# A change to a kernel

A Trainium2 kernel in Tile for eight cores. Each change is traced through the code before it is run; then its result is given, and at the end why.

## The inputs

From the reference program:

~~~python
kernel_name = 'mk_decoder_postln_d1_seqx_r4_24ba00'
~~~

The reference program's inputs, by name, type and shape, before any split over the cores:

~~~text
x: bfloat16 [8, 256, 256]
ctx_1024: bfloat16 [8, 256, 256]
L0_attn_W_kv: bfloat16 [256, 64]
L0_attn_g_kv: bfloat16 [64]
L0_attn_W_kdec: bfloat16 [64, 256]
L0_attn_W_vdec: bfloat16 [64, 256]
L0_attn_W_q: bfloat16 [256, 128]
L0_attn_W_qdec: bfloat16 [128, 256]
L0_attn_W_krope: bfloat16 [256, 512]
L0_attn_W_qrope: bfloat16 [128, 512]
L0_attn_W_o: bfloat16 [256, 256]
L0_xattn_W: bfloat16 [256, 256]
L0_xattn_b: bfloat16 [256]
L0_ffn_Wg: bfloat16 [256, 8]
L0_ffn_bg: bfloat16 [8]
L0_ffn_W1: bfloat16 [8, 256, 1024]
L0_ffn_b1: bfloat16 [8, 1024]
L0_ffn_W2: bfloat16 [8, 1024, 256]
L0_ffn_b2: bfloat16 [8, 256]
~~~

## The kernel

This version passes the check below.

~~~python
import numpy as np
import ml_dtypes
import concourse.bass as bass
import concourse.tile as tile
from concourse import mybir
BF = mybir.dt.bfloat16
F32 = mybir.dt.float32
F16 = mybir.dt.float16
I32 = mybir.dt.int32
U32 = mybir.dt.uint32
AF = mybir.ActivationFunctionType
OP = mybir.AluOpType
AX = mybir.AxisListType
ET = mybir.EngineType
CORES = ("core_a", "core_b", "hbm")
def input_shard_spec():
    return {"x": (CORES, None, None), "ctx_1024": (CORES, None, None)}
def _tables():
    inv = 1.0 / 10000.0 ** (np.arange(0, 32, 2, dtype=np.float32) / 32)
    fr = np.outer(np.arange(256, dtype=np.float32), inv)
    cos = np.cos(np.concatenate([fr, fr], -1)).T
    sin = np.sin(np.concatenate([fr, fr], -1)).T.copy()
    sin[:16] *= -1
    cos, sin = np.tile(cos, (4, 1)), np.tile(sin, (4, 1))
    rope = np.concatenate([cos, sin], 1).reshape(128, 2, 2, 128).transpose(0, 2, 1, 3).reshape(128, 512)
    par = (np.arange(128) // 16) % 2
    msk = np.stack([1 - par, par], 1).astype(np.float32)
    return [m.astype(ml_dtypes.bfloat16) for m in (rope, msk)]
def kernel(tc, ins, outs):
    nc = tc.nc
    PE, ACT, DVE, POOL, SP = nc.tensor, nc.scalar, nc.vector, nc.gpsimd, nc.sync
    ctx_ = []
    def open_(g):
        p = g.__enter__()
        ctx_.append(g)
        return p
    sb = open_(tc.sbuf_pool(name="sb", bufs=1))
    wk = open_(tc.sbuf_pool(name="wk", bufs=3))
    pb = open_(tc.psum_pool(name="pb", bufs=2))
    po = open_(tc.psum_pool(name="po", bufs=3))
    pj = open_(tc.psum_pool(name="pj", bufs=1))
    def big(dt=F32):
        return pb.tile([128, 2, 512] if dt == F32 else [128, 2, 1024], dt, tag="big", name="big")
    def small(dt=F32):
        return po.tile([128, 512] if dt == F32 else [128, 1024], dt, tag="small", name="small")
    c_rope, c_misc = [nc.inline_tensor(m, name="ctab%d" % i) for i, m in enumerate(_tables())]
    def load(eng, name, shape, src):
        t = sb.tile(shape, BF, name=name)
        eng.dma_start(out=t[:], in_=src)
        return t
    def kp(w):
        return ins[w].rearrange("(k p) n -> p k n", p=128)
    sched = tc.manual_schedule()
    sched.__enter__()
    ACT.preload_act_table_set("natural_log_exp_and_others")
    wz = sb.tile([128, 512], BF, name="wz")
    DVE.memset(wz[:], 0.0)
    onest = sb.tile([128, 128], BF, name="onest")
    DVE.memset(onest[:], 1.0)
    identt = sb.tile([128, 128], BF, name="identt")
    maskt = sb.tile([128, 128], BF, name="maskt")
    lowert = sb.tile([128, 128], BF, name="lowert")
    ident, lower, ones = identt[:], lowert[:], onest[:]
    POOL.affine_select(ident, ones, [[-1, 128]], OP.is_equal, 0.0, base=0, channel_multiplier=1)
    POOL.affine_select(maskt[:], wz[:, 0:128], [[1, 128]], OP.is_ge, -1e30, base=0, channel_multiplier=-1)
    x_sb = load(SP, "x_sb", [128, 2, 256], ins["x"][0].rearrange("(t p) d -> p t d", p=128))
    wkv = sb.tile([128, 2, 128], BF, name="wkv")
    DVE.memset(wkv[:], 0.0)
    SP.dma_start(out=wkv[:, :, 0:64], in_=kp("L0_attn_W_kv"))
    wq = load(SP, "wq", [128, 2, 128], kp("L0_attn_W_q"))
    wqr = load(SP, "wqr", [128, 1, 512], kp("L0_attn_W_qrope"))
    wkr = load(SP, "wkr", [128, 2, 512], kp("L0_attn_W_krope"))
    wqd = load(POOL, "wqd", [128, 256], ins["L0_attn_W_qdec"][:, :])
    wkd = load(POOL, "wkd", [64, 256], ins["L0_attn_W_kdec"][:, :])
    gkv = sb.tile([128, 1], BF, name="gkv")
    DVE.memset(gkv[:], 0.0)
    POOL.dma_start(out=gkv[0:64, :], in_=ins["L0_attn_g_kv"].rearrange("(p o) -> p o", o=1))
    wqdP = sb.tile([128, 16, 32], BF, name="wqdP")
    wkdP = sb.tile([128, 16, 32], BF, name="wkdP")
    DVE.memset(wqdP[:], 0.0)
    DVE.memset(wkdP[:], 0.0)
    POOL.tensor_copy(wqdP[:, :, 0:16], wqd[:].rearrange("p (h i) -> p h i", i=16))
    POOL.tensor_copy(wkdP[0:64, :, 0:16], wkd[:].rearrange("p (h i) -> p h i", i=16))
    misc = load(POOL, "misc", [128, 2], c_misc[:, :])
    xb = load(POOL, "xb", [128, 256], ins["L0_xattn_b"][:].partition_broadcast(128))
    b2 = load(POOL, "b2", [8, 256], ins["L0_ffn_b2"][:, :])
    wg = load(POOL, "wg", [128, 2, 8], kp("L0_ffn_Wg"))
    bg = load(POOL, "bg", [128, 8], ins["L0_ffn_bg"][:].partition_broadcast(128))
    b1 = sb.tile([128, 128], BF, name="b1")
    DVE.memset(b1[:], 0.0)
    POOL.dma_start(out=b1[0:64, :], in_=ins["L0_ffn_b1"].rearrange("e (j f) -> (e j) f", f=128))
    rope = load(SP, "rope", [128, 2, 2, 128], c_rope.rearrange("p (t c n) -> p t c n", t=2, c=2))
    wvd = sb.tile([128, 256], BF, name="wvd")
    DVE.memset(wvd[:], 0.0)
    SP.dma_start(out=wvd[0:64, :], in_=ins["L0_attn_W_vdec"][:, :])
    c_sb = load(SP, "c_sb", [128, 2, 256], ins["ctx_1024"][0].rearrange("(t p) d -> p t d", p=128))
    wo = load(SP, "wo", [128, 2, 256], kp("L0_attn_W_o"))
    xw = load(SP, "xw", [128, 2, 256], kp("L0_xattn_W"))
    epsk = sb.tile([128, 1], F32, name="epsk")
    DVE.memset(epsk[:], 1e-6)
    epsl = sb.tile([128, 1], F32, name="epsl")
    DVE.memset(epsl[:], 1e-5)
    vaug = sb.tile([128, 2, 16, 17], BF, name="vaug")
    DVE.memset(vaug[:, :, :, 16:17], 1.0)
    caug = sb.tile([128, 2, 16, 17], BF, name="caug")
    DVE.memset(caug[:, :, :, 16:17], 1.0)
    w1 = sb.tile([128, 8, 2, 1024], BF, name="w1")
    w2 = sb.tile([128, 8, 8, 256], BF, name="w2")
    for e in range(8):
        SP.dma_start(out=w1[:, e], in_=ins["L0_ffn_W1"][e].rearrange("(k p) f -> p k f", p=128))
        SP.dma_start(out=w2[:, e], in_=ins["L0_ffn_W2"][e].rearrange("(j p) d -> p j d", p=128))
    def transposed(dst_of, src, evac):
        ps = small(BF)
        for k in range(2):
            PE.transpose(ps[:, k * 128:k * 128 + 128], src[:, k * 128:k * 128 + 128], ident)
        evac(dst_of, ps[:, 0:256].rearrange("p (k n) -> p k n", k=2))
    def vcopy(d, s):
        DVE.tensor_copy(d, s)
    def acopy(d, s):
        ACT.copy(d, s)
    xT = sb.tile([128, 2, 256], BF, name="xT")
    junkp = pj.tile([128, 512], F32, name="junkp")
    def fill(n, w=512):
        for _ in range(n):
            PE.matmul(junkp[:, 0:w], wz[:, 0:128], wz[:, 0:w], start=True, stop=True)
    fill(5)
    transposed(xT[:, :, 0:128], x_sb[:, 0], acopy)
    transposed(xT[:, :, 128:256], x_sb[:, 1], vcopy)
    def rot(w, k, name):
        r = sb.tile([128, k, 512], BF, name=name)
        wv = w[:].rearrange("p k (h s i) -> p (k h) s i", s=2, i=16)
        rv = r[:].rearrange("p k (h s i) -> p (k h) s i", s=2, i=16)
        DVE.tensor_copy(rv[:, :, 0, :], wv[:, :, 1, :])
        DVE.tensor_copy(rv[:, :, 1, :], wv[:, :, 0, :])
        return r
    fill(1)
    pkt = big()
    pk = pkt[:, 0, 0:256]
    for k in range(2):
        PE.matmul(pk, wkv[:, k], xT[:, k], start=(k == 0), stop=(k == 1))
    pq = small()
    for k in range(2):
        PE.matmul(pq[:, 0:256], wq[:, k], xT[:, k], start=(k == 0), stop=(k == 1))
    sq = sb.tile([128, 256], BF, name="sq")
    ACT.activation(sq[:], pk, AF.Square)
    qcT = sb.tile([128, 256], BF, name="qcT")
    wqrR = rot(wqr, 1, "wqrR")
    DVE.tensor_copy(qcT[:], pq[:, 0:256])
    wkrR = rot(wkr, 2, "wkrR")
    pm = big()
    PE.matmul(pm[:, 0, 0:256], ones, sq[:], start=True, stop=True)
    fill(1)
    lnr = sb.tile([128, 256], F32, name="lnr")
    ACT.activation(lnr[:], pm[:, 0, 0:256], AF.Ln, bias=epsk[:], scale=1.0 / 64)
    rinv = sb.tile([128, 256], F32, name="rinv")
    ACT.activation(rinv[:], lnr[:], AF.Exp, scale=-0.5)
    kvT = sb.tile([128, 256], BF, name="kvT")
    SC1 = float(1.0 / np.sqrt(48.0))
    qkR = [sb.tile([128, 4, 2, 128], BF, name="qkR%d" % t) for t in range(2)]
    qkC = [sb.tile([128, 4, 2, 128], BF, name="qkC%d" % t) for t in range(2)]
    def unit_mm(t, g):
        ts = slice(t * 128, t * 128 + 128)
        gs = slice(g * 128, g * 128 + 128)
        ps = small()
        for i in range(2):
            for k in range(2):
                PE.matmul(ps[:, i * 256 + 128:i * 256 + 256], (wkrR if i else wkr)[:, k, gs], xT[:, k, ts],
                          start=(k == 0), stop=(k == 1))
        for i in range(2):
            PE.matmul(ps[:, i * 256:i * 256 + 128], (wqrR if i else wqr)[:, 0, gs], qcT[:, ts], start=True, stop=True)
        return ps
    def unit_raw(ps):
        raw = wk.tile([128, 512], BF, name="roperaw")
        ACT.copy(raw[:], ps[:])
        return raw
    def unit_rope(t, g, raw, via_act):
        if via_act:
            raw = unit_raw(raw)
        tmp = wk.tile([128, 512], BF, name="ropetmp")
        DVE.tensor_tensor(tmp[:].rearrange("p (c a n) -> p c a n", c=2, a=2), raw[:].rearrange("p (c a n) -> p c a n", c=2, a=2),
                          rope[:, t].unsqueeze(2).to_broadcast([128, 2, 2, 128]), OP.mult)
        return lambda: DVE.tensor_tensor(qkR[t][:, g].rearrange("p a n -> p (a n)"), tmp[:, 0:256], tmp[:, 256:512], OP.add)
    def unit(t, g, via_act):
        return unit_rope(t, g, unit_mm(t, g), via_act)
    def content(t, gp):
        ts = slice(t * 128, t * 128 + 128)
        pc = small()
        for gi in range(2):
            g = 2 * gp + gi
            o = pc[:, gi * 256:gi * 256 + 256]
            PE.matmul(o[:, 0:128], wqdP[:, 4 * g:4 * g + 4, :].rearrange("p h i -> p (h i)"), qcT[:, ts], start=True, stop=True)
            PE.matmul(o[:, 128:256], wkdP[:, 4 * g:4 * g + 4, :].rearrange("p h i -> p (h i)"), kvT[:, ts], start=True, stop=True)
        ACT.copy(qkC[t][:, 2 * gp:2 * gp + 2].rearrange("p b c n -> p (b c n)"), pc[:])
    def values(t):
        pv = small()
        PE.matmul(pv[:, 0:256], kvT[:, t * 128:t * 128 + 128], wvd[:], start=True, stop=True)
        ACT.copy(vaug[:, t, :, 0:16], pv[:, 0:256].rearrange("p (h i) -> p h i", i=16))
    def self_scores(t, todo):
        w = 128 * (t + 1) * len(todo[0][1])
        tiles = [big() for _ in todo]
        for ps, (rp, gps) in zip(tiles, todo):
            nm = 128 * len(gps)
            for ri in range(2):
                PE.matmul(ps[:, ri, 0:nm], ident, maskt[:].unsqueeze(1).to_broadcast([128, len(gps), 128]), start=True, stop=False)
        gps = todo[0][1]
        for kb in range(t, -1, -1):
            for gi, g in enumerate(gps):
                c0 = (gi + len(gps) * (kb != t)) * 128
                for src, first in ((qkC, True), (qkR, False)):
                    for ps, (rp, _) in zip(tiles, todo):
                        for ri in range(2):
                            r = 32 * (2 * rp + ri)
                            PE.matmul(ps[:, ri, c0:c0 + 128], src[kb][r:r + 32, g, 1, :], src[t][r:r + 32, g, 0, :],
                                      start=first and kb != t, stop=not first and (kb != t or gi == len(gps) - 1))
        res = []
        for ps, (rp, gps) in zip(tiles, todo):
            P = wk.tile([128, 2, w], BF, name="P%d" % t, bufs=4)
            ACT.activation(P[:], ps[:, :, 0:w], AF.Exp, scale=SC1)
            res.append((rp, gps, P))
        return res
    def self_av(t, o, rp, gps, P):
        nb = t + 1
        for ri in range(2):
            for gi, g in enumerate(gps):
                h = 4 * g + 2 * rp + ri
                for kb in range(nb):
                    c0 = (gi + len(gps) * (kb != t)) * 128
                    PE.matmul(o[:, h * 17:h * 17 + 17], P[:, ri, c0:c0 + 128], vaug[:, kb, h, :], start=(kb == 0), stop=(kb == nb - 1))
    rec = sb.tile([128, 4, 16], F32, name="rec")
    x1b = sb.tile([128, 2, 256], BF, name="x1b")
    x1T = sb.tile([128, 2, 256], BF, name="x1T")
    x2b = sb.tile([128, 2, 256], BF, name="x2b")
    x2T = sb.tile([128, 2, 256], BF, name="x2T")
    def ln_stats(z):
        st = wk.tile([128, 6], F32, name="st")
        DVE.bn_stats(st[:], z)
        mv = wk.tile([128, 2], F32, name="mv")
        DVE.bn_aggr(mv[:], st[:])
        return mv
    def ln_rstd(mv):
        rs = wk.tile([128, 1], F32, name="rs")
        ACT.activation(rs[:], mv[:, 1:2], AF.Ln, bias=epsl[:], scale=1.0)
        rs2 = wk.tile([128, 1], F32, name="rs2")
        ACT.activation(rs2[:], rs[:], AF.Exp, scale=-0.5)
        return rs2
    def ln_apply(out, z, mv, rs2):
        DVE.tensor_scalar(out, z, mv[:, 0:1], rs2[:], OP.subtract, OP.mult)
    def post(t, which, o):
        w, res, dst, dstT = ((wo, x_sb, x1b, x1T), (xwT, x1b, x2b, x2T))[which]
        ov = o[:, 0:272].rearrange("p (h i) -> p h i", i=17)
        rc = rec[:, 2 * which + t, :]
        DVE.reciprocal(rc.unsqueeze(2), ov[:, :, 16:17])
        att = wk.tile([128, 256], BF, name="att")
        DVE.tensor_tensor(att[:].rearrange("p (h i) -> p h i", i=16), ov[:, :, 0:16],
                          rc.unsqueeze(2).to_broadcast([128, 16, 16]), OP.mult)
        yield
        attT = wk.tile([128, 2, 128], BF, name="attT")
        transposed(attT[:], att[:], vcopy)
        yield
        pz = small()
        PE.matmul(pz[:, 0:256], ident, res[:, t], start=True, stop=False)
        if which:
            PE.matmul(pz[:, 0:256], ident, xb[:], start=False, stop=False)
        for k in range(2):
            PE.matmul(pz[:, 0:256], attT[:, k], w[:, k], start=False, stop=(k == 1))
        mv = ln_stats(pz[:, 0:256])
        yield
        rs2 = ln_rstd(mv)
        ln_apply(dst[:, t], pz[:, 0:256], mv, rs2)
        yield
        transposed(dstT[:, :, t * 128:t * 128 + 128], dst[:, t], vcopy)
        yield
    def x_scores(t, g, rp):
        ps = big()
        for par in range(2):
            for kb in range(2):
                c0 = (par * 2 + kb) * 128
                for ri in range(2):
                    r = 32 * (2 * rp + ri)
                    PE.matmul(ps[:, ri, c0:c0 + 128], ctxM[par][r:r + 32, g, kb * 128:kb * 128 + 128],
                              x1T[r:r + 32, g, t * 128:t * 128 + 128], start=True, stop=True)
        P = wk.tile([128, 2, 512], BF, name="Px", bufs=4)
        ACT.activation(P[:], ps[:], AF.Exp, scale=0.25)
        return P
    def x_av(t, o, g, rp, P):
        for ri in range(2):
            for par in range(2):
                h = 8 * g + 2 * (2 * rp + ri) + par
                for kb in range(2):
                    c0 = (par * 2 + kb) * 128
                    PE.matmul(o[:, h * 17:h * 17 + 17], P[:, ri, c0:c0 + 128], caug[:, kb, h, :], start=(kb == 0), stop=(kb == 1))
    ctxM = [sb.tile([128, 2, 256], BF, name="ctxM%d" % i) for i in range(2)]
    pm32 = sb.tile([128, 2], F32, name="pm32")
    xwT = sb.tile([128, 2, 256], BF, name="xwT")
    b2T = sb.tile([128, 2, 8], F32, name="b2T")
    ctxT = sb.tile([128, 2, 256], BF, name="ctxT")
    def prep_ctx():
        POOL.tensor_copy(pm32[:], misc[:])
        for t in range(2):
            transposed(ctxT[:, :, t * 128:t * 128 + 128], c_sb[:, t], vcopy)
        for i in range(2):
            POOL.tensor_scalar(ctxM[i][:], ctxT[:], pm32[:, i:i + 1], None, OP.mult)
    def prep_misc():
        for t in range(2):
            transposed(xwT[:, :, t * 128:t * 128 + 128], xw[:, t], vcopy)
        pbt = small(BF)
        for k in range(2):
            PE.transpose(pbt[:, k * 8:k * 8 + 8], b2[:, k * 128:k * 128 + 128], ident[0:8, 0:8])
        DVE.tensor_copy(b2T[:], pbt[:, 0:16].rearrange("p (k e) -> p k e", k=2))
    G01, G23 = (0, 1), (2, 3)
    jobs = [(g, rp) for g in range(2) for rp in range(2)]
    P0, P1, X0, X1 = [], [], [], []
    def s0(*todo):
        P0.extend(self_scores(0, todo))
    def s1(rp, gps):
        P1.extend(self_scores(1, [(rp, gps)]))
    def xs(t, i):
        (X0, X1)[t].append(jobs[i] + (x_scores(t, *jobs[i]),))
    DVE.scalar_tensor_tensor(kvT[:], pk, gkv[:, 0:1], rinv[:], OP.mult, OP.mult)
    a0 = unit(0, 0, False)
    a1 = unit(0, 1, True)
    a0(), a1()
    content(0, 0)
    a0 = unit(0, 2, False)
    a1 = unit(0, 3, True)
    a0(), a1()
    s0((0, G01), (1, G01))
    a0 = unit(1, 0, False)
    psu = unit_mm(1, 1)
    content(0, 1)
    a1 = unit_rope(1, 1, psu, True)
    a0(), a1()
    content(1, 0)
    s0((0, G23), (1, G23))
    values(0)
    a0 = unit(1, 2, False)
    psu = unit_mm(1, 3)
    a0()
    raw = unit_raw(psu)
    s1(0, G01)
    POOL.tensor_copy(caug[:, :, :, 0:16], c_sb[:].rearrange("p t (h i) -> p t h i", i=16))
    o0 = small()
    for a in P0:
        self_av(0, o0, *a)
    p00 = post(0, 0, o0)
    next(p00)
    unit_rope(1, 3, raw, False)()
    s1(1, G01)
    values(1)
    content(1, 1)
    next(p00)
    prep_ctx()
    s1(0, G23)
    next(p00)
    o1 = small()
    self_av(1, o1, *P1[0])
    next(p00)
    s1(1, G23)
    self_av(1, o1, *P1[1])
    fill(1)
    next(p00)
    self_av(1, o1, *P1[2])
    self_av(1, o1, *P1[3])
    xs(0, 0)
    p01 = post(1, 0, o1)
    next(p01)
    xs(0, 1)
    next(p01)
    prep_misc()
    xs(0, 2)
    next(p01)
    q0 = small()
    x_av(0, q0, *X0[0])
    next(p01)
    xs(0, 3)
    x_av(0, q0, *X0[1])
    fill(1)
    next(p01)
    x_av(0, q0, *X0[2])
    xs(1, 0)
    x_av(0, q0, *X0[3])
    p10 = post(0, 1, q0)
    next(p10)
    xs(1, 1)
    fill(1)
    xs(1, 2)
    next(p10)
    q1 = small()
    x_av(1, q1, *X1[0])
    xs(1, 3)
    x_av(1, q1, *X1[1])
    next(p10)
    x_av(1, q1, *X1[2])
    fill(1)
    x_av(1, q1, *X1[3])
    p11 = post(1, 1, q1)
    next(p11)
    next(p10)
    fill(1)
    next(p11)
    next(p10)
    next(p11)
    fill(2)
    next(p11)
    fill(2)
    next(p11)
    POOL.affine_select(lower, ones, [[1, 128]], OP.is_gt, 0.0, base=0, channel_multiplier=-1)
    iota5 = sb.tile([128, 512], F16, name="iota5")
    POOL.iota(iota5[:], [[1, 512]], base=0, channel_multiplier=0, allow_small_or_imprecise_dtypes=True)
    iota8 = sb.tile([128, 8], F32, name="iota8")
    POOL.iota(iota8[:], [[1, 8]], base=0, channel_multiplier=0, allow_small_or_imprecise_dtypes=True)
    xg = sb.tile([128, 2, 768], BF, name="xg")
    POOL.memset(xg[:, :, 512:768], 0.0)
    ye = [sb.tile([128, 2, 256], BF, name="ye%d" % i) for i in range(2)]
    for y in ye:
        POOL.memset(y[:], 0.0)
    sched.__exit__(None, None, None)
    def layernorm(z, out):
        mv = ln_stats(z)
        ln_apply(out, z, mv, ln_rstd(mv))
    pg = small()
    for t in range(2):
        for k in range(2):
            PE.matmul(pg[:, t * 8:t * 8 + 8], x2T[:, k, t * 128:t * 128 + 128], wg[:, k], start=(k == 0), stop=(k == 1))
    lg = sb.tile([128, 2, 8], F32, name="lg")
    DVE.tensor_tensor(lg[:], pg[:, 0:16].rearrange("p (t e) -> p t e", t=2),
                      bg[:].unsqueeze(1).to_broadcast([128, 2, 8]), OP.add)
    mx = sb.tile([128, 2, 8], F32, name="mx")
    ix = sb.tile([128, 2, 8], U32, name="ix")
    for t in range(2):
        DVE.max(mx[:, t], lg[:, t])
        DVE.max_index(ix[:, t], mx[:, t], lg[:, t])
    ixf = sb.tile([128, 2, 2, 1], F32, name="ixf")
    DVE.tensor_copy(ixf[:], ix[:, :, 0:2].unsqueeze(3))
    oh = sb.tile([128, 4, 2, 8], BF, name="oh")
    ixb = ixf[:].rearrange("p t r o -> p (t r) o").to_broadcast([128, 4, 8])
    i8b = iota8[:].unsqueeze(1).to_broadcast([128, 4, 8])
    DVE.tensor_tensor(oh[:, :, 0], i8b, ixb, OP.is_equal)
    DVE.tensor_tensor(oh[:, :, 1], i8b, ixb, OP.is_gt)
    pr = small()
    for i in range(4):
        PE.matmul(pr[:, 0:16], ones, oh[:, i].rearrange("p a e -> p (a e)"), start=(i == 0), stop=(i == 3))
    for i in range(2):
        PE.matmul(pr[:, 16:24], lower, oh[:, i, 0], start=(i == 0), stop=(i == 1))
    for i in range(4):
        PE.matmul(pr[:, 24:32], ones if i < 2 else lower, oh[:, i, 0], start=(i == 0), stop=(i == 3))
    cnt = sb.tile([128, 16], F32, name="cnt")
    DVE.tensor_copy(cnt[:], pr[:, 0:16])
    cnti = sb.tile([1, 16], I32, name="cnti")
    DVE.tensor_scalar(cnti[:, 0:8], cnt[0:1, 0:8], 1.0, None, OP.max)
    DVE.tensor_copy(cnti[:, 8:16], cnt[0:1, 8:16])
    pos = sb.tile([128, 2, 8], F32, name="pos")
    DVE.tensor_tensor(pos[:], pr[:, 16:32].rearrange("p (t e) -> p t e", t=2),
                      cnt[:, 8:16].unsqueeze(1).to_broadcast([128, 2, 8]), OP.add)
    psel = sb.tile([128, 2, 2, 8], F32, name="psel")
    for t in range(2):
        DVE.tensor_tensor(psel[:, t], oh[:, 2 * t:2 * t + 2, 0, :], pos[:, t].unsqueeze(1).to_broadcast([128, 2, 8]), OP.mult)
    pp = sb.tile([128, 2, 2], F32, name="pp")
    DVE.tensor_reduce(pp[:], psel[:], AX.X, OP.add)
    dl = sb.tile([128, 2], F32, name="dl")
    DVE.tensor_tensor(dl[:], mx[:, :, 1], mx[:, :, 0], OP.subtract)
    wts = sb.tile([128, 2, 2], F32, name="wts")
    ee = sb.tile([128, 2], F32, name="ee")
    ACT.activation(ee[:], dl[:], AF.Exp)
    junk = sb.tile([128, 2], F32, name="junk")
    ACT.activation(junk[:], ee[:], AF.Gelu)
    e1 = sb.tile([128, 2], F32, name="e1")
    DVE.tensor_scalar(e1[:], ee[:], 1.0, None, OP.add)
    DVE.reciprocal(wts[:, 0], e1[:])
    DVE.tensor_tensor(wts[:, 1], wts[:, 0], ee[:], OP.mult)
    G = sb.tile([128, 2, 512], BF, name="G")
    T = sb.tile([128, 2, 512], BF, name="T")
    for t in range(2):
        a0 = wk.tile([128, 512], BF, name="a0")
        DVE.tensor_scalar(a0[:], iota5[:], pp[:, t, 0:1], None, OP.is_equal)
        DVE.scalar_tensor_tensor(G[:, t], iota5[:], pp[:, t, 1:2], a0[:], OP.is_equal, OP.add)
    px = big()
    for k in range(2):
        for t in range(2):
            PE.matmul(px[:, k], x2b[:, t, k * 128:k * 128 + 128], G[:, t], start=(t == 0), stop=(t == 1))
    DVE.tensor_copy(xg[:, 0, 0:512], px[:, 0])
    ACT.copy(xg[:, 1, 0:512], px[:, 1])
    engs = [ET.PE, ET.Activation, ET.DVE]
    _, nreg = nc.values_load_multi_w_load_instructions(
        cnti[0:1, 0:8], engines=engs, min_val=1, max_val=256,
        skip_runtime_bounds_check_because="counts of tokens per expert")
    _, oreg = nc.values_load_multi_w_load_instructions(
        cnti[0:1, 8:16], engines=[ET.DVE], min_val=0, max_val=512,
        skip_runtime_bounds_check_because="prefix sums of counts")
    yT = sb.tile([128, 2, 768], BF, name="yT")
    hT = [sb.tile([128, 8, 256], BF, name="hT%d" % i) for i in range(2)]
    def mm1(e):
        n = nreg[e]
        s0, s1, s2 = (PE.shape_register(3 * e + i) for i in range(3))
        PE.move_shape([s0, s1, s2], [[(1, n)], [(0, n), (1, 2)], [(1, n), (256, 2)]])
        xe = xes[e]
        sa = ACT.shape_register(e)
        ACT.move_shape([sa], [[(1, n), (256, 4)]])
        for jh in range(2):
            ps = big()
            pv = ps[:].rearrange("p b (j n) -> p (b j) n", n=256)
            for b in range(2):
                c0 = e * 8 + jh * 4 + b * 2
                rhs = ident[:, c0:c0 + 2].unsqueeze(2).to_broadcast([128, 2, 256])
                PE.matmul(pv[:, 2 * b:2 * b + 2, :].shape_from_register(s2), b1[:], rhs.shape_from_register(s1),
                          start=True, stop=False)
                for jj in range(2):
                    j = jh * 4 + b * 2 + jj
                    for k in range(2):
                        PE.matmul(pv[:, 2 * b + jj, :].shape_from_register(s0), w1[:, e, k, j * 128:j * 128 + 128],
                                  xe[:, k, :].shape_from_register(s0),
                                  start=False, stop=(k == 1 and jj == 1))
            ACT.activation(hT[e % 2][:, jh * 4:jh * 4 + 4, :].shape_from_register(sa),
                           pv.shape_from_register(sa), AF.Gelu)
    def mm2(e):
        s0 = PE.shape_register(3 * e)
        sd = DVE.shape_register(e)
        DVE.move_shape([sd], [[(1, nreg[e])]])
        ps = small()
        for dt in range(2):
            for j in range(8):
                PE.matmul(ps[:, dt * 256:dt * 256 + 256].shape_from_register(s0), w2[:, e, j, dt * 128:dt * 128 + 128],
                          hT[e % 2][:, j, :].shape_from_register(s0), start=(j == 0), stop=(j == 7))
        for dt in range(2):
            DVE.tensor_scalar(ye[e % 2][:, dt, :].shape_from_register(sd),
                              ps[:, dt * 256:dt * 256 + 256].shape_from_register(sd),
                              b2T[:, dt, e:e + 1], None, OP.add)
        DVE.tensor_copy(yT[:, :, bass.ds(oreg[e], 256)], ye[e % 2][:])
    xes = [sb.tile([128, 2, 256], BF, name="xe%d" % e) for e in range(8)]
    with tc.manual_schedule(engines={ET.PE, ET.Activation, ET.DVE}):
        for e in range(8):
            DVE.tensor_copy(xes[e][:], xg[:, :, bass.ds(oreg[e], 256)])
        for t in range(2):
            t0 = wk.tile([128, 512], BF, name="t0")
            t1 = wk.tile([128, 512], BF, name="t1")
            DVE.tensor_scalar(t0[:], iota5[:], pp[:, t, 0:1], wts[:, 0, t:t + 1], OP.is_equal, OP.mult)
            DVE.tensor_scalar(t1[:], iota5[:], pp[:, t, 1:2], wts[:, 1, t:t + 1], OP.is_equal, OP.mult)
            DVE.tensor_tensor(T[:, t], t0[:], t1[:], OP.add)
        mm1(0)
        TT = sb.tile([128, 4, 256], BF, name="TT")
        for s in range(4):
            pt = small(BF)
            for t in range(2):
                PE.transpose(pt[:, t * 128:t * 128 + 128], T[:, t, s * 128:s * 128 + 128], ident)
            DVE.tensor_copy(TT[:, s], pt[:, 0:256])
        for e in range(1, 8):
            mm1(e)
            mm2(e - 1)
        mm2(7)
        ACT.preload_act_table_set("natural_log_exp_and_others")
    ys = sb.tile([128, 4, 256], BF, name="ys")
    py = big(BF)
    for s in range(4):
        for dt in range(2):
            PE.transpose(py[:, 0, s * 256 + dt * 128:s * 256 + dt * 128 + 128], yT[:, dt, s * 128:s * 128 + 128], ident)
    DVE.tensor_copy(ys[:], py[:, 0].rearrange("p (s n) -> p s n", s=4))
    mine = [sb.tile([128, 256], BF, name="mine%d" % t) for t in range(2)]
    every = [sb.tile([128, 8, 256], BF, name="every%d" % t) for t in range(2)]
    with tc.collective(replica_groups=[list(range(8))], shared_outs=[e[:] for e in every], sems=2) as cc:
        recv = cc.sems
        for t in range(2):
            pz = small()
            PE.matmul(pz[:, 0:256], ident, x2b[:, t], start=True, stop=False)
            for s in range(4):
                PE.matmul(pz[:, 0:256], TT[:, s, t * 128:t * 128 + 128], ys[:, s], start=False, stop=(s == 3))
            layernorm(pz[:, 0:256], mine[t][:])
            cc.remote_dma_broadcast_einops(every[t][:], mine[t][:], remote_sem=recv[t], repeat="R p f -> S p R f")
        for t in range(2):
            cc.wait_inc(recv[t], 16, acquire=[every[t][:]])
            SP.dma_start(out=outs[0].rearrange("b (t p) d -> t p b d", p=128)[t], in_=every[t][:])
    for g in reversed(ctx_):
        g.__exit__(None, None, None)
~~~

## The check

Each version is built for the chip and then run in the instruction-level simulator with its race detector on. The run must end, and the outputs must be finite and agree with the reference within bounds. A version can fail by a data race, a semaphore race, a deadlock, NaN or inf, wrong values, a read of memory that it has not written, or a refusal by the build. The simulator fills memory that was never written with NaN and refuses most reads of bytes that still belong to an earlier tile. Tile gives a tile its slot at its first write; tiles of one tag take their slots in the order in which the code first writes them, while other ready work may be reordered; a deadlock over slots is found when the kernel is built. The race detector takes semaphore waits and drains, with what follows from them, as order. Queue order serves between TensorE's matmuls and transposes, except in the row-tile case below; on another engine it does not order a compute instruction's write after an earlier compute instruction's read, whatever the distance. It also counts as data races, when nothing orders them, two engines on one PSUM bank and 32-partition quadrant, reads included; two matmuls from different row tiles of one tiling mode into one bank and quadrant; and two Pool instructions in which different Q7 cores both read or both write the same 16 partitions, the cores being counted from each operand's start partition. A wait on an engine's compute instruction covers its earlier compute instructions. Most reads of SBUF or PSUM bytes last written under another tensor's name are refused, padding included.

## Change 1, to the kernel above

~~~diff
--- before.py
+++ after.py
@@ -85,7 +85,7 @@
     xb = load(POOL, "xb", [128, 256], ins["L0_xattn_b"][:].partition_broadcast(128))
     b2 = load(POOL, "b2", [8, 256], ins["L0_ffn_b2"][:, :])
     wg = load(POOL, "wg", [128, 2, 8], kp("L0_ffn_Wg"))
-    bg = load(POOL, "bg", [128, 8], ins["L0_ffn_bg"][:].partition_broadcast(128))
+    bg = load(POOL, "bg", [1, 8], ins["L0_ffn_bg"].rearrange("(o n) -> o n", o=1))
     b1 = sb.tile([128, 128], BF, name="b1")
     DVE.memset(b1[:], 0.0)
     POOL.dma_start(out=b1[0:64, :], in_=ins["L0_ffn_b1"].rearrange("e (j f) -> (e j) f", f=128))
@@ -307,6 +307,27 @@
         for k in range(2):
             PE.transpose(pbt[:, k * 8:k * 8 + 8], b2[:, k * 128:k * 128 + 128], ident[0:8, 0:8])
         DVE.tensor_copy(b2T[:], pbt[:, 0:16].rearrange("p (k e) -> p k e", k=2))
+    iota5 = sb.tile([128, 512], F16, name="iota5")
+    iota8 = sb.tile([128, 8], F32, name="iota8")
+    mx = sb.tile([128, 2, 8], F32, name="mx")
+    ix = sb.tile([128, 2, 8], U32, name="ix")
+    oh = sb.tile([128, 2, 2, 2, 8], BF, name="oh")
+    ohs = sb.tile([128, 2, 2, 8], BF, name="ohs")
+    eg0 = sb.tile([128, 8], BF, name="eg0")
+    def route(t):
+        pg = small()
+        for k in range(2):
+            PE.matmul(pg[:, 0:8], x2T[:, k, t * 128:t * 128 + 128], wg[:, k], start=(k == 0), stop=False)
+        PE.matmul(pg[:, 0:8], ones[0:1, :], bg[:], start=False, stop=True)
+        DVE.max(mx[:, t], pg[:, 0:8])
+        DVE.max_index(ix[:, t], mx[:, t], pg[:, 0:8])
+        ixb = ix[:, t, 0:2].unsqueeze(2).to_broadcast([128, 2, 8])
+        i8b = iota8[:].unsqueeze(1).to_broadcast([128, 2, 8])
+        DVE.tensor_tensor(oh[:, t, 0], i8b, ixb, OP.is_equal)
+        DVE.tensor_tensor(oh[:, t, 1], i8b, ixb, OP.is_gt)
+        DVE.tensor_tensor(ohs[:, t], oh[:, t, :, 0], oh[:, t, :, 1], OP.add)
+        if t == 0:
+            DVE.tensor_tensor(eg0[:], ohs[:, 0, 0], ohs[:, 0, 1], OP.add)
     G01, G23 = (0, 1), (2, 3)
     jobs = [(g, rp) for g in range(2) for rp in range(2)]
     P0, P1, X0, X1 = [], [], [], []
@@ -400,100 +421,88 @@
     next(p11)
     next(p10)
     next(p11)
+    route(0)
     fill(2)
     next(p11)
     fill(2)
     next(p11)
+    route(1)
     POOL.affine_select(lower, ones, [[1, 128]], OP.is_gt, 0.0, base=0, channel_multiplier=-1)
-    iota5 = sb.tile([128, 512], F16, name="iota5")
     POOL.iota(iota5[:], [[1, 512]], base=0, channel_multiplier=0, allow_small_or_imprecise_dtypes=True)
-    iota8 = sb.tile([128, 8], F32, name="iota8")
     POOL.iota(iota8[:], [[1, 8]], base=0, channel_multiplier=0, allow_small_or_imprecise_dtypes=True)
-    xg = sb.tile([128, 2, 768], BF, name="xg")
-    POOL.memset(xg[:, :, 512:768], 0.0)
-    ye = [sb.tile([128, 2, 256], BF, name="ye%d" % i) for i in range(2)]
-    for y in ye:
-        POOL.memset(y[:], 0.0)
-    sched.__exit__(None, None, None)
-    def layernorm(z, out):
-        mv = ln_stats(z)
-        ln_apply(out, z, mv, ln_rstd(mv))
-    pg = small()
-    for t in range(2):
-        for k in range(2):
-            PE.matmul(pg[:, t * 8:t * 8 + 8], x2T[:, k, t * 128:t * 128 + 128], wg[:, k], start=(k == 0), stop=(k == 1))
-    lg = sb.tile([128, 2, 8], F32, name="lg")
-    DVE.tensor_tensor(lg[:], pg[:, 0:16].rearrange("p (t e) -> p t e", t=2),
-                      bg[:].unsqueeze(1).to_broadcast([128, 2, 8]), OP.add)
-    mx = sb.tile([128, 2, 8], F32, name="mx")
-    ix = sb.tile([128, 2, 8], U32, name="ix")
-    for t in range(2):
-        DVE.max(mx[:, t], lg[:, t])
-        DVE.max_index(ix[:, t], mx[:, t], lg[:, t])
-    ixf = sb.tile([128, 2, 2, 1], F32, name="ixf")
-    DVE.tensor_copy(ixf[:], ix[:, :, 0:2].unsqueeze(3))
-    oh = sb.tile([128, 4, 2, 8], BF, name="oh")
-    ixb = ixf[:].rearrange("p t r o -> p (t r) o").to_broadcast([128, 4, 8])
-    i8b = iota8[:].unsqueeze(1).to_broadcast([128, 4, 8])
-    DVE.tensor_tensor(oh[:, :, 0], i8b, ixb, OP.is_equal)
-    DVE.tensor_tensor(oh[:, :, 1], i8b, ixb, OP.is_gt)
     pr = small()
-    for i in range(4):
-        PE.matmul(pr[:, 0:16], ones, oh[:, i].rearrange("p a e -> p (a e)"), start=(i == 0), stop=(i == 3))
-    for i in range(2):
-        PE.matmul(pr[:, 16:24], lower, oh[:, i, 0], start=(i == 0), stop=(i == 1))
-    for i in range(4):
-        PE.matmul(pr[:, 24:32], ones if i < 2 else lower, oh[:, i, 0], start=(i == 0), stop=(i == 3))
-    cnt = sb.tile([128, 16], F32, name="cnt")
-    DVE.tensor_copy(cnt[:], pr[:, 0:16])
+    gt1 = ohs[:, 1, 1].unsqueeze(1).to_broadcast([128, 2, 8])
+    PE.matmul(pr[:, 0:16], ones, ohs[:, 0].rearrange("p a e -> p (a e)"), start=True, stop=False)
+    PE.matmul(pr[:, 0:16], ones, ohs[:, 1].rearrange("p a e -> p (a e)"), start=False, stop=True)
+    pos = pr[:, 16:32].rearrange("p (t e) -> p t e", t=2)
+    PE.matmul(pos, ones, gt1, start=True, stop=False)
+    PE.matmul(pos[:, 0], lower, ohs[:, 0, 0], start=False, stop=False)
+    PE.matmul(pos[:, 0], ones, ohs[:, 0, 1], start=False, stop=False)
+    PE.matmul(pos[:, 1], lower, ohs[:, 1, 0], start=False, stop=False)
+    PE.matmul(pos[:, 1], ones, eg0[:], start=False, stop=True)
     cnti = sb.tile([1, 16], I32, name="cnti")
-    DVE.tensor_scalar(cnti[:, 0:8], cnt[0:1, 0:8], 1.0, None, OP.max)
-    DVE.tensor_copy(cnti[:, 8:16], cnt[0:1, 8:16])
-    pos = sb.tile([128, 2, 8], F32, name="pos")
-    DVE.tensor_tensor(pos[:], pr[:, 16:32].rearrange("p (t e) -> p t e", t=2),
-                      cnt[:, 8:16].unsqueeze(1).to_broadcast([128, 2, 8]), OP.add)
+    DVE.tensor_scalar(cnti[:, 0:8], pr[0:1, 0:8], 1.0, None, OP.max)
+    DVE.tensor_copy(cnti[:, 8:16], pr[0:1, 8:16])
     psel = sb.tile([128, 2, 2, 8], F32, name="psel")
-    for t in range(2):
-        DVE.tensor_tensor(psel[:, t], oh[:, 2 * t:2 * t + 2, 0, :], pos[:, t].unsqueeze(1).to_broadcast([128, 2, 8]), OP.mult)
+    DVE.tensor_tensor(psel[:], oh[:, :, 0], pos.unsqueeze(2).to_broadcast([128, 2, 2, 8]), OP.mult)
     pp = sb.tile([128, 2, 2], F32, name="pp")
     DVE.tensor_reduce(pp[:], psel[:], AX.X, OP.add)
-    dl = sb.tile([128, 2], F32, name="dl")
-    DVE.tensor_tensor(dl[:], mx[:, :, 1], mx[:, :, 0], OP.subtract)
-    wts = sb.tile([128, 2, 2], F32, name="wts")
-    ee = sb.tile([128, 2], F32, name="ee")
-    ACT.activation(ee[:], dl[:], AF.Exp)
-    junk = sb.tile([128, 2], F32, name="junk")
-    ACT.activation(junk[:], ee[:], AF.Gelu)
-    e1 = sb.tile([128, 2], F32, name="e1")
-    DVE.tensor_scalar(e1[:], ee[:], 1.0, None, OP.add)
-    DVE.reciprocal(wts[:, 0], e1[:])
-    DVE.tensor_tensor(wts[:, 1], wts[:, 0], ee[:], OP.mult)
-    G = sb.tile([128, 2, 512], BF, name="G")
-    T = sb.tile([128, 2, 512], BF, name="T")
-    for t in range(2):
-        a0 = wk.tile([128, 512], BF, name="a0")
-        DVE.tensor_scalar(a0[:], iota5[:], pp[:, t, 0:1], None, OP.is_equal)
-        DVE.scalar_tensor_tensor(G[:, t], iota5[:], pp[:, t, 1:2], a0[:], OP.is_equal, OP.add)
-    px = big()
-    for k in range(2):
-        for t in range(2):
-            PE.matmul(px[:, k], x2b[:, t, k * 128:k * 128 + 128], G[:, t], start=(t == 0), stop=(t == 1))
-    DVE.tensor_copy(xg[:, 0, 0:512], px[:, 0])
-    ACT.copy(xg[:, 1, 0:512], px[:, 1])
-    engs = [ET.PE, ET.Activation, ET.DVE]
+    engs = [ET.PE, ET.Activation]
     _, nreg = nc.values_load_multi_w_load_instructions(
         cnti[0:1, 0:8], engines=engs, min_val=1, max_val=256,
         skip_runtime_bounds_check_because="counts of tokens per expert")
     _, oreg = nc.values_load_multi_w_load_instructions(
-        cnti[0:1, 8:16], engines=[ET.DVE], min_val=0, max_val=512,
+        cnti[0:1, 8:16], engines=[ET.DVE, ET.Activation], min_val=0, max_val=512,
         skip_runtime_bounds_check_because="prefix sums of counts")
-    yT = sb.tile([128, 2, 768], BF, name="yT")
+    xgs = [sb.tile([128, 768], BF, name="xgs%d" % k) for k in range(2)]
+    for k in range(2):
+        POOL.memset(xgs[k][:, 512:768], 0.0)
+    dl = sb.tile([128, 2], F32, name="dl")
+    wts = sb.tile([128, 2, 2], F32, name="wts")
+    ee = sb.tile([128, 2], F32, name="ee")
+    e1 = sb.tile([128, 2], F32, name="e1")
+    junk = sb.tile([128, 2], F32, name="junk")
+    for h in range(2):
+        hs = slice(h * 256, h * 256 + 256)
+        px = small()
+        n = 0
+        for t in range(2):
+            for r in range(2):
+                a = wk.tile([128, 256], BF, name="a0", bufs=8)
+                DVE.tensor_scalar(a[:], iota5[:, hs], pp[:, t, r:r + 1], None, OP.is_equal)
+                PE.matmul(px[:, 0:256], x2b[:, t, 0:128], a[:], start=(n == 0), stop=(n == 3))
+                n += 1
+                PE.matmul(px[:, 256:512], x2b[:, t, 128:256], a[:], start=(n == 1), stop=(n == 4))
+        if h == 0:
+            DVE.tensor_tensor(dl[:], mx[:, :, 1], mx[:, :, 0], OP.subtract)
+            ACT.activation(ee[:], dl[:], AF.Exp)
+            ACT.activation(junk[:], ee[:], AF.Gelu)
+        DVE.tensor_copy(xgs[0][:, hs], px[:, 0:256])
+        ACT.copy(xgs[1][:, hs], px[:, 256:512])
+    DVE.tensor_scalar(e1[:], ee[:], 1.0, None, OP.add)
+    DVE.reciprocal(wts[:, 0], e1[:])
+    DVE.tensor_tensor(wts[:, 1], wts[:, 0], ee[:], OP.mult)
+    T = sb.tile([128, 2, 512], BF, name="T")
+    for t in range(2):
+        t0 = wk.tile([128, 512], BF, name="t0")
+        t1 = wk.tile([128, 512], BF, name="t1")
+        POOL.tensor_scalar(t0[:], iota5[:], pp[:, t, 0:1], wts[:, 0, t:t + 1], OP.is_equal, OP.mult)
+        POOL.tensor_scalar(t1[:], iota5[:], pp[:, t, 1:2], wts[:, 1, t:t + 1], OP.is_equal, OP.mult)
+        POOL.tensor_tensor(T[:, t], t0[:], t1[:], OP.add)
+    yTs = [sb.tile([128, 768], BF, name="yT%d" % k) for k in range(2)]
     hT = [sb.tile([128, 8, 256], BF, name="hT%d" % i) for i in range(2)]
+    m2 = [junkp, small()]
+    PE.matmul(m2[1][:], wz[:, 0:128], wz[:], start=True, stop=True)
+    xes = [xgs]
+    for e in range(1, 8):
+        xe = [sb.tile([128, 256], BF, name="xe%d_%d" % (e, k)) for k in range(2)]
+        for k in range(2):
+            DVE.tensor_copy(xe[k][:], xgs[k][:, bass.ds(oreg[e], 256)])
+        xes.append(xe)
     def mm1(e):
         n = nreg[e]
         s0, s1, s2 = (PE.shape_register(3 * e + i) for i in range(3))
         PE.move_shape([s0, s1, s2], [[(1, n)], [(0, n), (1, 2)], [(1, n), (256, 2)]])
-        xe = xes[e]
         sa = ACT.shape_register(e)
         ACT.move_shape([sa], [[(1, n), (256, 4)]])
         for jh in range(2):
@@ -508,52 +517,47 @@
                     j = jh * 4 + b * 2 + jj
                     for k in range(2):
                         PE.matmul(pv[:, 2 * b + jj, :].shape_from_register(s0), w1[:, e, k, j * 128:j * 128 + 128],
-                                  xe[:, k, :].shape_from_register(s0),
+                                  xes[e][k][:, 0:256].shape_from_register(s0),
                                   start=False, stop=(k == 1 and jj == 1))
             ACT.activation(hT[e % 2][:, jh * 4:jh * 4 + 4, :].shape_from_register(sa),
                            pv.shape_from_register(sa), AF.Gelu)
-    def mm2(e):
+    def mm2(e, act):
         s0 = PE.shape_register(3 * e)
-        sd = DVE.shape_register(e)
-        DVE.move_shape([sd], [[(1, nreg[e])]])
-        ps = small()
+        ps = m2[e % 2]
         for dt in range(2):
             for j in range(8):
                 PE.matmul(ps[:, dt * 256:dt * 256 + 256].shape_from_register(s0), w2[:, e, j, dt * 128:dt * 128 + 128],
                           hT[e % 2][:, j, :].shape_from_register(s0), start=(j == 0), stop=(j == 7))
         for dt in range(2):
-            DVE.tensor_scalar(ye[e % 2][:, dt, :].shape_from_register(sd),
-                              ps[:, dt * 256:dt * 256 + 256].shape_from_register(sd),
-                              b2T[:, dt, e:e + 1], None, OP.add)
-        DVE.tensor_copy(yT[:, :, bass.ds(oreg[e], 256)], ye[e % 2][:])
-    xes = [sb.tile([128, 2, 256], BF, name="xe%d" % e) for e in range(8)]
-    with tc.manual_schedule(engines={ET.PE, ET.Activation, ET.DVE}):
-        for e in range(8):
-            DVE.tensor_copy(xes[e][:], xg[:, :, bass.ds(oreg[e], 256)])
-        for t in range(2):
-            t0 = wk.tile([128, 512], BF, name="t0")
-            t1 = wk.tile([128, 512], BF, name="t1")
-            DVE.tensor_scalar(t0[:], iota5[:], pp[:, t, 0:1], wts[:, 0, t:t + 1], OP.is_equal, OP.mult)
-            DVE.tensor_scalar(t1[:], iota5[:], pp[:, t, 1:2], wts[:, 1, t:t + 1], OP.is_equal, OP.mult)
-            DVE.tensor_tensor(T[:, t], t0[:], t1[:], OP.add)
-        mm1(0)
-        TT = sb.tile([128, 4, 256], BF, name="TT")
-        for s in range(4):
+            dst, src = yTs[dt][:, bass.ds(oreg[e], 256)], ps[:, dt * 256:dt * 256 + 256]
+            if act and dt:
+                ACT.activation(dst, src, AF.Identity, bias=b2T[:, dt, e:e + 1])
+            else:
+                DVE.tensor_scalar(dst, src, b2T[:, dt, e:e + 1], None, OP.add)
+    TT = sb.tile([128, 4, 256], BF, name="TT")
+    mm1(0)
+    for e in range(1, 8):
+        mm1(e)
+        mm2(e - 1, e < 7)
+        if e == 6:
             pt = small(BF)
-            for t in range(2):
-                PE.transpose(pt[:, t * 128:t * 128 + 128], T[:, t, s * 128:s * 128 + 128], ident)
-            DVE.tensor_copy(TT[:, s], pt[:, 0:256])
-        for e in range(1, 8):
-            mm1(e)
-            mm2(e - 1)
-        mm2(7)
-        ACT.preload_act_table_set("natural_log_exp_and_others")
+            for s in range(4):
+                for t in range(2):
+                    PE.transpose(pt[:, s * 256 + t * 128:s * 256 + t * 128 + 128], T[:, t, s * 128:s * 128 + 128], ident)
+            DVE.tensor_copy(TT[:], pt[:].rearrange("p (s n) -> p s n", s=4))
+    ACT.preload_act_table_set("natural_log_exp_and_others")
+    mm2(7, True)
     ys = sb.tile([128, 4, 256], BF, name="ys")
-    py = big(BF)
+    py = small(BF)
     for s in range(4):
         for dt in range(2):
-            PE.transpose(py[:, 0, s * 256 + dt * 128:s * 256 + dt * 128 + 128], yT[:, dt, s * 128:s * 128 + 128], ident)
-    DVE.tensor_copy(ys[:], py[:, 0].rearrange("p (s n) -> p s n", s=4))
+            PE.transpose(py[:, s * 256 + dt * 128:s * 256 + dt * 128 + 128], yTs[dt][:, s * 128:s * 128 + 128], ident)
+    DVE.tensor_copy(ys[:, 0:2], py[:, 0:512].rearrange("p (s n) -> p s n", s=2))
+    ACT.copy(ys[:, 2:4], py[:, 512:1024].rearrange("p (s n) -> p s n", s=2))
+    sched.__exit__(None, None, None)
+    def layernorm(z, out):
+        mv = ln_stats(z)
+        ln_apply(out, z, mv, ln_rstd(mv))
     mine = [sb.tile([128, 256], BF, name="mine%d" % t) for t in range(2)]
     every = [sb.tile([128, 8, 256], BF, name="every%d" % t) for t in range(2)]
     with tc.collective(replica_groups=[list(range(8))], shared_outs=[e[:] for e in every], sems=2) as cc:
~~~

### Trace

1. Hunks in order.
- `bg` becomes a [1, 8] SBUF row, loaded without a broadcast.
- After `prep_misc`: tiles `iota5`, `iota8`, `mx`, `ix`, `oh`, `ohs`, `eg0` are made, and `route(t)` is defined (one `small` slot, matmuls, DVE ops).
- In the main sequence `route(0)` and `route(1)` are inserted; the `iota5`/`iota8` tile calls leave their old place, but their `POOL.iota` lines stay.
- Routing sums move into `pr` columns 0:16 and 16:32; `cnt`, the SBUF copy `pos`, `ixf` and `lg` go.
- `xg` becomes `xgs[0]`, `xgs[1]`; `G` goes; `px` becomes one `small` bank per half `h`, with `a0` at bufs=8.
- `T` is built on Pool. `yT` becomes `yTs[0..1]`; `ye` goes; `m2` is `junkp` plus one held `small`.
- `mm2` writes `yTs` directly from DVE or ACT; `TT` and `py` use one `small` bank each; `sched.__exit__` moves after `ys`.

2. `bg`. The bias enters by `PE.matmul(pg[:, 0:8], ones[0:1, :], bg[:], start=False, stop=True)`: K=1, M=128, N=8, both operands at partition 0 and in BF16. It adds bg[e] to every row. The group starts at k=0 and runs alone in its bank, so the written bits stand. The values close.

3. The routing one-hots. `ixb` is [128, 2, 8] over (r, e); `oh[:, t, 0]` holds equality and `oh[:, t, 1]` holds greater-than. `ohs[:, t]` adds r=0 and r=1, giving [a, e]. `eg0` is eq + gt for t=0. Comparing a U32 `ix` with an F32 `iota8` is fine at these sizes, since VectorE converts integers to fp32, exact below 2^24. Shapes agree.

4. Who writes `iota8` before `route` reads it? The read is `i8b = iota8[:].unsqueeze(1).to_broadcast([128, 2, 8])`, used in two `DVE.tensor_tensor` calls per `route`. The only write in the new text is `POOL.iota(iota8[:], [[1, 8]], ...)`. The order in the main sequence is: `next(p11)`, `route(0)`, `fill(2)`, `next(p11)`, `fill(2)`, `next(p11)`, `route(1)`, then `POOL.affine_select(lower, ...)`, `POOL.iota(iota5[:] ...)`, `POOL.iota(iota8[:] ...)`. Both calls come before the write.

5. Could something rescue step 4? Tile derives dependences from the order of the accesses as written. The read comes first, so no read-after-write edge from the iota to either `route` exists; a later write could only be held behind the read. The whole stretch also lies inside `sched`, which now closes only after `ys`. `prep_misc` makes no iota, and `sb.tile(...)` itself writes nothing. `iota8` has its own name in `sb` with bufs=1, so no earlier tile of that tag holds its bytes. At `route(0)` the tile has no first write, hence nothing valid to read. This is a read of never-written memory on every schedule.

6. `iota5`, by contrast, is first read in the `a` loop of the `h` section, after its `POOL.iota`. That one closes.

7. `pr`. `pr[:, 0:16]` is a completed two-matmul group. Then `PE.matmul(pos, ones, gt1, start=True, stop=False)` clears the bits of the whole bank, but the first group needs no more adds and its data stay. The four later matmuls fall on columns whose bits the broadcast matmul set, so they add. pos[t=0] is gt1 + lower·eq0 + gt0; pos[t=1] is gt1 + lower·eq1 + eq0 + gt0, through `eg0`. These are the old sums. `psel` has one PSUM input, `pos`, and one SBUF input, which is legal.

8. `px`, which interleaves two groups in one bank. `small()` is [128, 512] F32, 2 KiB, one bank. First trip (t=0, r=0): n=0, `px[:, 0:256]` has start=True; `n += 1`; `px[:, 256:512]` has `start=(n == 1)`, also True. Does the second start harm the first half? The Trainium skill's PSUM page states that `first_mm` clears the written bits of the whole 2 KiB bank on the quadrants written, and that a group left open there overwrites at its next matmul. Second trip: n=1, `px[:, 0:256]` has start=False on clear bits, so it overwrites.

9. Rest of that loop: trips three and four have the bits set again and add. The right half has its bits set at its own start and keeps all four terms. The left half holds terms (0,1), (1,0), (1,1) and has lost (0,0). Thus `xgs[0]` would lack every token of rows 0 to 127 routed by first choice, for both h. That is a second, independent fault.

10. `nreg` is loaded for PE and ACT only. DVE no longer uses it, as `sd` and its `move_shape` are gone. `oreg` is loaded on DVE and ACT, and both address `yTs` with it. The offset is at most 512 and 512 + 256 = 768, inside the row. `xes[0] = xgs` suits oreg[0] = 0.

11. `mm2` reads 256 columns although the matmul may write n < 256. `junkp` was filled over 512 columns by `fill`, and `m2[1]` by `PE.matmul(m2[1][:], wz[:, 0:128], wz[:], ...)`, so the tails are written. Experts run in ascending order, so each tail in `yTs` is overwritten by the next expert; the 512 valid columns end right.

12. Slots and space. PSUM stays at 4 + 3 + 1 = 8 banks. After the held `m2[1]`, the later `small` tiles are `pt`, `py` and two `pz`; `m2[1]` ends at `mm2(7)`, before `py` is written. SBUF loses `G` and `ye` and gains about 1 KiB in `a0`, so no shortage arises there. Pool touches only SBUF in building `T`.

13. Ranking. The `iota8` read of step 4 comes first and is certain, before any routing sum exists. The lost partial sum of step 8 comes later and would be a fault on its own. The forecast is a failure by a read of `iota8` before anything has written it; a builder that rejects an unallocated tile would meet the same line.

Verdict before the run: it reads memory that it has not written, or goes out of bounds (chance of passing: 2 in 100).

### Result

The version read memory that it had not written, or went out of bounds.

~~~text
concourse.bass_interp.WorkerFailure: Worker process crashed during simulation: 1 (exit code 1), 2 (exit code 1), 3 (exit code 1), 4 (exit code 1), 5 (exit code 1), 6 (exit code 1), 7 (exit code 1), 8 (exit code 1)
Worker 1 raised RuntimeError: Attempt to read data for sbuf tensor iota8_253 (id: 62) accessed memory that's uninitialized
(The other workers' errors are in this exception's `raised`, and on stderr.)
~~~

## Trying a fix

Step 4 found it: `iota8_253` in worker 1's message is the `iota8` tile that `route(0)` reads before its `POOL.iota`. The write moves ahead of `route(0)`. Step 8's separate slip is mended too: each half of `px` runs its four matmuls as one unbroken group.

~~~diff
--- before.py
+++ after.py
@@ -422,4 +422,5 @@
     next(p10)
     next(p11)
+    POOL.iota(iota8[:], [[1, 8]], base=0, channel_multiplier=0, allow_small_or_imprecise_dtypes=True)
     route(0)
     fill(2)
@@ -430,5 +431,4 @@
     POOL.affine_select(lower, ones, [[1, 128]], OP.is_gt, 0.0, base=0, channel_multiplier=-1)
     POOL.iota(iota5[:], [[1, 512]], base=0, channel_multiplier=0, allow_small_or_imprecise_dtypes=True)
-    POOL.iota(iota8[:], [[1, 8]], base=0, channel_multiplier=0, allow_small_or_imprecise_dtypes=True)
     pr = small()
     gt1 = ohs[:, 1, 1].unsqueeze(1).to_broadcast([128, 2, 8])
@@ -466,12 +466,14 @@
         hs = slice(h * 256, h * 256 + 256)
         px = small()
-        n = 0
+        sel = []
         for t in range(2):
             for r in range(2):
                 a = wk.tile([128, 256], BF, name="a0", bufs=8)
                 DVE.tensor_scalar(a[:], iota5[:, hs], pp[:, t, r:r + 1], None, OP.is_equal)
-                PE.matmul(px[:, 0:256], x2b[:, t, 0:128], a[:], start=(n == 0), stop=(n == 3))
-                n += 1
-                PE.matmul(px[:, 256:512], x2b[:, t, 128:256], a[:], start=(n == 1), stop=(n == 4))
+                sel.append(a)
+        for k in range(2):
+            for n in range(4):
+                PE.matmul(px[:, k * 256:k * 256 + 256], x2b[:, n // 2, k * 128:k * 128 + 128], sel[n][:],
+                          start=(n == 0), stop=(n == 3))
         if h == 0:
             DVE.tensor_tensor(dl[:], mx[:, :, 1], mx[:, :, 0], OP.subtract)
~~~

The first read of `iota8` now follows its write, and Tile can order Pool before DVE. The second start in `px` comes only after the left half has all four terms. Four `a0` tiles live per half fit in bufs=8, so no slot wait can close a cycle. What remains is a fault past `route(0)` that the first stop hid, such as the mixed U32 and F32 compare or the direct writes of `yTs`. Chance of passing: 80 in 100.

The patched version passed the check.

The pass confirms the two mends together; neither mend ran alone, so the `px` regrouping is not proven by itself, and the patched version was not run on a chip. The patch cures the fault: `iota8` now holds data before `route(0)` reads it. It gives up only the alternation of left and right `px` matmuls; early routing, the single `small` bank and the split `xgs` all stay.

## Why change 1 failed

A read needs a write ahead of it in the code: dependences follow the accesses as written, so a later `POOL.iota` can only be held behind the reads. The check refuses this read of never-written memory. Before the change, the comparison stood after the iota. On a chip, too, the one-hots would come from bytes the kernel never set (not run).

For `px`, the rule is the one step 8 takes from the PSUM page: a start clears the written bits of its whole bank on the quadrants written, so a group still open there overwrites its sum so far at its next matmul.

The trace in hindsight. Steps 4 and 5 decided the result, and the message confirms them.

Step 7 is loose where it writes "pos[t=0] is gt1 + lower·eq0 + gt0; pos[t=1] is gt1 + lower·eq1 + eq0 + gt0": the `gt1` and `gt0` terms, and `eq0` in the second, are products with `ones`. The verdict that the old sums result still holds.

Steps 8 and 9 recount the written bits correctly, but no run reached that fault by itself. The patched version lacks it, since the right half starts only after the left half's four matmuls.

Step 1 is wrong to give `TT` a `small` bank: `TT` is an SBUF tile, and the bank is that of `pt`, from which it is copied.

To carry over. When reads of a constant tile are moved earlier in a kernel, check that the instruction that fills it still stands ahead of them; moving the `tile()` call alone supplies no data. When two accumulation groups are interleaved, check that they do not share a PSUM bank and quadrant if both set `start=True`.
